# A change to a kernel

A Trainium2 kernel in raw Bass. Each change is traced through the code before it is run; then its result is given, and at the end why.

## The inputs

The reference program's inputs, by name, type and shape:

~~~text
x: float32 [16, 128, 512]
ctx_1024: float32 [16, 2048, 512]
L0_xattn_wq: float32 [512, 512]
L0_xattn_bq: float32 [512]
L0_xattn_wk: float32 [512, 512]
L0_xattn_bk: float32 [512]
L0_xattn_wv: float32 [512, 512]
L0_xattn_bv: float32 [512]
L0_xattn_wo: float32 [512, 512]
L0_xattn_bo: float32 [512]
L0_attn_in_proj_w: float32 [2048, 512]
L0_attn_conv_w: float32 [1024, 4]
L0_attn_conv_b: float32 [1024]
L0_attn_x_proj_w: float32 [64, 1024]
L0_attn_dt_proj_w: float32 [1024, 32]
L0_attn_dt_proj_b: float32 [1024]
L0_attn_A_log: float32 [1024, 16]
L0_attn_D: float32 [1024]
L0_attn_out_proj_w: float32 [512, 1024]
L0_attn_mlp_w1: float32 [2048, 512]
L0_attn_mlp_b1: float32 [2048]
L0_attn_mlp_w2: float32 [512, 2048]
L0_attn_mlp_b2: float32 [512]
L0_attn_norm1_w: float32 [512]
L0_ffn_cond: float32 [4, 2048, 256]
L0_ffn_mask: float32 [4, 2048]
L0_ffn_W_shared: float32 [512, 512]
L0_ffn_W_expert: float32 [512, 512]
L0_ffn_W_gate: float32 [512, 7]
L0_ffn_bias: float32 [512]
~~~

## The kernel

This version passes the check below. Parts that the changes do not touch are left out, as marked.

~~~python
from contextlib import ExitStack
import numpy as np
import concourse.bass as bass
from concourse import mybir
F32 = mybir.dt.float32
F32R = mybir.dt.float32r
ALU = mybir.AluOpType
ACT = mybir.ActivationFunctionType
AX = mybir.AxisListType
P = 128
LN_EPS = 1e-5
RMS_EPS = 1e-6
class Chain:
    def __init__(self, eng, sem):
        self.eng, self.sem, self.base, self.n = eng, sem, 0, 0
    def __call__(self, ins):
        self.n += 1
        ins.then_inc(self.sem, 1)
        self.eng.wait_ge(self.sem, self.base + self.n)
    def enter(self, i, per_iteration, before):
        self.base, self.n = i * per_iteration + before, 0
    def leave(self, per_iteration, iterations, before):
        assert self.n == per_iteration, (self.n, per_iteration)
        self.base, self.n = 0, before + per_iteration * iterations
def project_queries(nc, x, wq_t, bq, q_dram):
    batches, _, width = x.shape
    chunks = width // P
    group = 4
    steps = batches // group
    T = group * P
    with ExitStack() as ctx:
        def sb(name, shape, dt=F32):
            return ctx.enter_context(nc.sbuf_tensor(name, shape, dt))
        def sem(name):
            return ctx.enter_context(nc.semaphore(name))
# ... lines 36 to 58 left out
        q_v = q_dram.rearrange("(s b) p g t -> s p b g t", b=group)
        @block.sync
        def _(sp):
            sp.sem_inc(q_stored, 16)
# ... lines 63 to 65 left out
            def step(i, last):
                if not last:
# ... lines 68 to 71 left out
            with sp.Fori(0, steps - 1) as i:
                step(i, False)
            step(steps - 1, True)
# ... lines 75 to 83 left out
        def _(dve):
            chain = Chain(dve, dve_order)
            with dve.Fori(0, steps) as i:
                chain.enter(i, 2, 0)
# ... lines 88 to 90 left out
                chain(ins)
# ... lines 92 to 96 left out
                chain(dve.reciprocal(rstd[:], std[:]))
                for b in range(group):
                    ins = dve.tensor_scalar(xn[:, b, :], x_sb[:, b, :], moments[:, b, 0:1], rstd[:, b:b + 1],
                                            ALU.subtract, ALU.mult)
                ins.then_inc(xn_ready, 1)
            chain.leave(2, steps, 0)
        @block.scalar
        def _(act):
            act.wait_ge(ident_ready, 3)
            act.wait_ge(weights_loaded, 32)
            with act.Fori(0, steps) as i:
                act.wait_ge(moments_ready, i + 1)
                act.activation(std[:], moments[:, :, 1], ACT.Sqrt, bias=eps[:, 0:1]).then_inc(std_ready, 1)
                for b in range(group):
                    act.wait_ge(turned, i * group + b + 1)
                    act.copy(xn_t[:, :, b * P:(b + 1) * P],
# ... lines 113 to 119 left out
        def _(pe):
            pe.wait_ge(ident_ready, 3)
            pe.wait_ge(weights_loaded, 32)
            pe.sem_inc(xn_t_ready, 2)
            with pe.Fori(0, steps) as i:
# ... lines 125 to 127 left out
                    for k in range(chunks):
                        ins = pe.transpose(turned_ps[:, b % 2, k * P:(k + 1) * P],
                                           xn[:, b, k * P:(k + 1) * P], ident[:])
                    ins.then_inc(turned, 1)
                pe.wait_ge(xn_t_ready, (i + 1) * group + 2)
                for g in range(chunks):
                    if g >= 2:
                        pe.wait_ge(q_ready, i * chunks + g - 1)
                    for k in range(chunks):
                        ins = pe.matmul(q_ps[:, g % 2, :], wq[:, k, g * P:(g + 1) * P], xn_t[:, k, :],
                                        start=(k == 0), stop=(k == chunks - 1))
                    ins.then_inc(product_ready, 1)
def cross_attention(nc, ctx_t, wk_t, wv_t, bk, bv, q_dram, attn_dram, heads):
    batches, width, keys = ctx_t.shape
    chunks = width // P
    block_keys = 512
    blocks = keys // block_keys
    per_block = block_keys // P
    tiles = keys // P
    hd = width // heads
    row_tiles = P // hd
    scale = float(hd) ** -0.5
    queries = P
    assert heads == chunks * row_tiles and per_block == chunks and row_tiles == 4
    QW = chunks * queries
    k_per_batch = blocks * chunks
    max_units = blocks * chunks * 2
    exp_units = tiles * 2
    with ExitStack() as ctx:
        def sb(name, shape, dt=F32):
            return ctx.enter_context(nc.sbuf_tensor(name, shape, dt))
        def sem(name):
# ... lines 160 to 178 stand in the diff
        bk_sb, bv_sb = sb("bk_sb", [P, chunks]), sb("bv_sb", [P, chunks])
        scores = ctx.enter_context(nc.psum_tensor("scores", [P, chunks, QW], F32))
        proj = ctx.enter_context(nc.psum_tensor("proj", [P, 2, 512], F32))
        o_acc = ctx.enter_context(nc.psum_tensor("o_acc", [P, QW], F32))
# ... lines 183 to 189 stand in the diff
        k_hi_ready, k_lo_ready = sem("k_hi_ready"), sem("k_lo_ready")
        v_ready = sem("v_ready")
        max_scores = sem("max_scores")
# ... lines 193 to 237 stand in the diff
            pool.wait_ge(ident_ready, 1)
            pool.affine_select(out=ident[:], in_=ident[:], compare_op=ALU.not_equal, fill=1.0, base=0,
# ... lines 240 to 263 stand in the diff
                for s in range(blocks):
                    n = i * blocks + s
                    for g in range(chunks):
                        act.wait_ge(proj_ready, n * 2 * chunks + g + 1)
                        act.activation(k_hi[:, g, s * block_keys:(s + 1) * block_keys], proj[:, g % 2, :],
                                       ACT.Identity, bias=bk_sb[:, g:g + 1]).then_inc(k_hi_ready, 1)
# ... lines 270 to 289 stand in the diff
            dve.memset(q_lo[:].bitcast(mybir.dt.uint32), 0).then_inc(weights_split, 1)
            dve.wait_ge(weights_loaded, 32)
            for n, (hi, lo) in enumerate(((wk_hi, wk_lo), (wv_hi, wv_lo))):
# ... lines 293 to 306 stand in the diff
                for js, qs in diagonal:
                    ins = dve.tensor_copy(q_hi[js, :, qs], q_raw[js])
                ins.then_inc(q_split, 1)
                dve.wait_ge(q_split, i * 2 + 1)
                for js, qs in diagonal:
# ... lines 312 to 334 stand in the diff
                dve.wait_ge(pad_turned, i + 1)
# ... lines 336 to 365 stand in the diff
                steps = [(lhs(k), rhs(k)) for lhs, rhs in products for k in range(chunks)]
# ... lines 367 to 453 stand in the diff
    inner = w_out_t.shape[0]
    taps = conv_w.shape[2]
    rank = w_dt_t.shape[0]
    states = a_log.shape[2]
    chunks, inner_chunks = width // P, inner // P
    group = 2
    steps = batches // group
    T = group * seq
    pairs = inner_chunks // 2
    in_pairs = 2 * pairs
    SG = 2
    groups = states // SG
    units = groups * pairs
    rows = rank + 2 * states
    bc_slots = 4
    half = inner_chunks // 2
    assert seq == P and inner_chunks == 2 * chunks == 8 and 2 * rows == P and pairs == 4
    assert steps % 2 == 0 and rank % 32 == 0
    PE_OUT_LAST, PE_HEADS, PE_TURN, PE_IN, PE_X, PE_DT, PE_OUT = (0, 1), (3, 4), 6, 8, 19, (21, 23), (30, 31)
    ACT_SQUARES, ACT_RSTD, ACT_XN_T, ACT_IN, ACT_U, ACT_DBC, ACT_EXP, ACT_LOG = 5, 7, 8, 11, (14, 18), 21, (25, 27), (28, 30)
    DVE_SUM, DVE_X1, DVE_ZM, DVE_CONV, DVE_LOW = 2, 5, 6, 10, 20
    DVE_T, DVE_ONE_PLUS, DVE_DT, DVE_DT_U = (22, 24), (25, 27), (27, 29), 28
    with ExitStack() as ctx:
        def sb(name, shape, dt=F32):
            return ctx.enter_context(nc.sbuf_tensor(name, shape, dt))
        def psum(name, shape):
            return ctx.enter_context(nc.psum_tensor(name, shape, F32))
        def sem(name):
            return ctx.enter_context(nc.semaphore(name))
        wo = sb("b_wo", [P, chunks, width])
        w_in = sb("b_w_in", [P, chunks, 2 * inner])
        w_x = sb("b_w_x", [P, inner_chunks, 2, rows])
# ... lines 486 to 536 left out
        summed = sem("b_summed")
# ... lines 538 to 543 left out
        attn_v = attn_dram.rearrange("(s b) p g t -> s p b g t", b=group)
# ... lines 545 to 547 left out
        def run_steps(eng, front, body, finish):
            front(0, 0)
            body(0, 0, True, False)
            with eng.Fori(0, (steps - 2) // 2) as k:
# ... lines 552 to 556 left out
        def _(sp):
            sp.sem_inc(zm_stored, 32)
# ... lines 559 to 563 left out
            for part in range(2):
                cols = slice(part * inner, (part + 1) * inner)
                sp.dma_start(w_in[:, :, cols], w_in_v[:, :, cols]).then_inc((x_half_loaded, z_half_loaded)[part], 16)
                if part == 0:
# ... lines 568 to 576 left out
            def step(j, first, last):
                if not last:
# ... lines 579 to 582 left out
                if not first:
                    sp.wait_ge(zm_ready, j - 1)
                    sp.dma_start(zm_v[j - 2], mix[:]).then_inc(zm_stored, 16)
                if not last:
                    sp.wait_ge(x1_stored, (j + 1) * 16)
                    sp.dma_start(x1[:], x_v[j + 1]).then_inc(x_loaded, 16)
            step(0, True, False)
            step(1, True, False)
            with sp.Fori(2, steps - 1) as j:
                step(j, False, False)
            step(steps - 1, False, True)
# ... lines 594 to 600 left out
        def _(pool):
# ... lines 602 to 612 left out
            def body(i, par, first, last):
                for m in range(units):
# ... lines 615 to 619 left out
                    pool.wait_ge(summed, i * units + m + 1)
                    pool.tensor_tensor(
                        drive[:, m % 4], dt_u[:, 2 * p:2 * p + 2, :].unsqueeze(1).to_broadcast([P, SG, 2, T]),
                        bc[:, g % bc_slots, 0].unsqueeze(2).to_broadcast([P, SG, 2, T]), ALU.mult
# ... lines 624 to 626 left out
        def _(act):
            act.wait_ge(ready, 7)
            def take_squares(t):
                for b in range(group):
                    act.wait_ge(sum_ready, t * group + b + 1 + 2 * group)
                    act.activation(squares, mix[:, b, :].rearrange("p (c t) -> p c t", t=seq), ACT.Square, scale=float(width) ** -0.5,
# ... lines 633 to 636 left out
                act.activation(out_rstd[:], out_rstd[:], ACT.Exp, scale=-0.5).then_inc(out_rstd_ready, 1)
            def take_variance(j):
# ... lines 639 to 641 left out
                act.activation(rstd[:], rstd[:], ACT.Exp, scale=-0.5).then_inc(rstd_ready, 1)
            def take_turned(j):
                for b in range(group):
                    act.wait_ge(turned, j * group + b + 1)
                    act.copy(xn_t[:, :, b * P:(b + 1) * P],
                             work[:, b, :].rearrange("p (k t) -> p k t", t=P)).then_inc(xn_t_ready, 1)
            def take_in(j, par, n):
                act.wait_ge(in_ready, j * in_pairs + n + 1)
                if n < pairs:
                    act.wait_ge(conv_ready, j * pairs + n + 1)
                    act.copy(padded[:, n % 2, :, taps - 1:],
                             work[:, n % 2, :].rearrange("p (r t) -> p r t", t=seq)).then_inc(in_taken, 1)
                else:
# ... lines 655 to 657 left out
                    act.copy(gate[:, par, c:c + 2, :],
# ... lines 659 to 667 left out
            def take_dbc(j, par):
                act.wait_ge(dbc_product, j + 1)
                act.copy(dt_low[0:rank, :], work[0:rank, 0, 0:T])
                act.copy(dbc[:, par, :], work[:, 0, 0:T]).then_inc(dbc_ready, 1)
            def exp_of_abs(j, par, h):
# ... lines 673 to 677 left out
                act.activation(exp_neg[h], exp_neg[h], ACT.Exp, scale=-1.0).then_inc(exp_ready, 1)
# ... lines 679 to 681 left out
            def take_bc(i, g, which):
                act.wait_ge(bc_product, i * 2 * groups + 2 * g + which + 1)
                act.copy(bc[:, g % bc_slots, which], bc_ps[:, which, :].rearrange("p (s t) -> p s t", t=T)
                         ).then_inc(bc_ready, 1)
            def front(j, par):
# ... lines 687 to 702 left out
                act.activation(a_neg[:], a_neg[:], ACT.Exp, bias=0.0).then_inc(ready, 1)
                act.wait_ge(ready, 10)
            def body(i, par, first, last):
                j = i + 1
                for m in range(units):
# ... lines 708 to 711 left out
                    for s in range(SG):
                        for cc in range(2):
                            c = 2 * p + cc
                            ins = act.activation(
                                decay[:, m % 2, s, cc, :, 1:],
                                dt[:, par, c, :].rearrange("p (b t) -> p b t", t=seq)[:, :, 1:], ACT.Exp,
                                scale=a_neg[:, c, g * SG + s:g * SG + s + 1])
                    ins.then_inc(decay_ready, 1)
                    if m % pairs < 2 and not (last and g == groups - 1):
                        if not first or g > 2:
# ... lines 722 to 726 left out
                    if not first and m == ACT_SQUARES:
                        take_squares(i - 1)
                    if last:
# ... lines 730 to 746 left out
            act.sem_inc(bc_ready, 2)
            run_steps(act, front, body, lambda: take_squares(steps - 1))
        TAIL_LINKS, FRONT_LINKS, END_LINKS = 0, group + 1 + pairs * 2 * (taps - 1) + 2, pairs
        @block.vector
        def _(dve):
            chain = Chain(dve, dve_order)
            dve.sem_inc(scanned, 2)
            dve.sem_inc(conv_ready, 2)
            dve.sem_inc(y_ready, pairs)
            dve.sem_inc(sum_ready, 2 * group)
            dve.wait_ge(ready, 7)
            dve.tensor_tensor(selector[:], ident[:, 0:rows], ident[:, rows:2 * rows], ALU.add).then_inc(ready, 1)
            dve.wait_ge(heads_loaded, HEADS_LOADED)
            def add_heads(j, par):
                dve.wait_ge(x_loaded, j * 16 + 16)
                for b in range(group):
                    dve.wait_ge(o_ready, j * group + b + 1)
                    chain(dve.tensor_tensor(x1[:, b, :], work[:, b, :], x1[:, b, :], ALU.add))
                dve.tensor_tensor(x1[:], x1[:], bo_sb[:].unsqueeze(1).to_broadcast([P, group, width]),
                                  ALU.add).then_inc(x1_ready, 1)
# ... lines 767 to 769 left out
                chain(ins)
# ... lines 771 to 775 left out
                for b in range(group):
                    ins = dve.tensor_scalar(xn[:, par, b, :], x1[:, b, :], moments[:, b, 0:1], rstd[:, b:b + 1],
                                            ALU.subtract, ALU.mult)
                ins.then_inc(xn_ready, 1)
            def convolve(j, par, p):
                dve.wait_ge(in_taken, j * in_pairs + p + 1)
                for c in (2 * p, 2 * p + 1):
                    r = (c % 2) * group
                    out = u[:, par, c, :].rearrange("p (b t) -> p b t", t=seq)
                    for k in range(taps):
                        src = padded[:, p % 2, r:r + group, k:k + seq]
                        tap = conv_w_sb[:, c, k:k + 1]
                        if k == 0:
                            ins = dve.tensor_scalar(out, src, tap, None, ALU.mult)
                        else:
                            ins = dve.scalar_tensor_tensor(out, src, tap, out, ALU.mult, ALU.add)
                        if k < taps - 1:
                            chain(ins)
                ins.then_inc(conv_ready, 1)
            def take_low(j, par):
                dve.wait_ge(dbc_ready, j + 1)
                dve.tensor_tensor(dbc[rows:2 * rows, par, :], work[rows:2 * rows, 0, 0:T],
                                  dbc[rows:2 * rows, par, :].bitcast(F32), ALU.subtract).then_inc(low_ready, 1)
# ... lines 799 to 802 left out
            def add_one(j, h):
# ... lines 804 to 806 left out
                dve.tensor_scalar(one_plus, exp_neg[h], 1.0, None, ALU.add).then_inc(one_plus_ready, 1)
                dve.wait_ge(one_plus_ready, j * 4 + 2 * h + 1)
                dve.scalar_tensor_tensor(exp_neg[h], one_plus, -1.0, exp_neg[h], ALU.add,
                                         ALU.subtract).then_inc(one_plus_ready, 1)
            def make_dt(j, par, h):
                dve.wait_ge(log_ready, j * 2 + h + 1)
                part = by_row(dt[:, par, h * half:(h + 1) * half, :])
                chain(dve.scalar_tensor_tensor(part, part, 0.0, one_plus, ALU.max, ALU.add))
                dve.tensor_tensor(part, part, exp_neg[h], ALU.subtract).then_inc(dt_ready, 1)
            def make_dt_u(j, par, p):
                dve.wait_ge(dt_ready, j * 2 + p // 2 + 1)
                pair = slice(2 * p, 2 * p + 2)
                dve.tensor_tensor(dt_u[:, pair, :], dt[:, par, pair, :], u[:, par, pair, :],
                                  ALU.mult).then_inc(dt_u_ready, 1)
            def end_pair(i, par, p):
                dve.wait_ge(summed, i * units + (groups - 1) * pairs + p + 1 + 4)
                dve.wait_ge(gate_ready, i + 1)
                for cc in range(2):
                    c = 2 * p + cc
                    ins = dve.scalar_tensor_tensor(u[:, par, c, :], u[:, par, c, :], d_sb[:, c:c + 1],
                                                   y_ps[:, p, cc * T:(cc + 1) * T], ALU.mult, ALU.add)
                chain(ins)
                pair = slice(2 * p, 2 * p + 2)
                dve.tensor_tensor(gate[:, par, pair, :], u[:, par, pair, :], gate[:, par, pair, :],
                                  ALU.mult).then_inc(y_ready, 1)
            def add_input(t, par):
                dve.wait_ge(zm_stored, t * 16 + 32)
                for b in range(group):
                    dve.wait_ge(out_ready, t * group + b + 1)
                    dve.tensor_tensor(mix[:, b, :], work[:, b, :], xn[:, par, b, :], ALU.add).then_inc(sum_ready, 1)
            def normalise(t):
                dve.wait_ge(out_rstd_ready, t + 1)
                for b in range(group):
                    ins = dve.scalar_tensor_tensor(mix[:, b, :], mix[:, b, :], out_rstd[:, b:b + 1], norm_sb[:],
                                                   ALU.mult, ALU.mult)
                ins.then_inc(zm_ready, 1)
            def front(j, par):
                chain.base, chain.n = 0, 0
# ... lines 845 to 858 left out
                dve.tensor_scalar(a_neg[:], a_neg[:], -1.0, None, ALU.mult).then_inc(ready, 1)
                assert chain.n == FRONT_LINKS
            def body(i, par, first, last):
                j = i + 1
                done = FRONT_LINKS + (FRONT_LINKS + END_LINKS - 1)
                per_step = TAIL_LINKS + FRONT_LINKS + END_LINKS
                chain.base, chain.n = (FRONT_LINKS if first else (i - 1) * per_step + done), 0
                for m in range(units):
# ... lines 867 to 869 left out
                    if not first or m > 1:
                        dve.wait_ge(y_part, i * units + m - 1)
                    dve.tensor_tensor_scan(state[:, m % 2].rearrange("p n c t -> p (n c t)"),
                                           decay[:, m % 2].rearrange("p n c b t -> p (n c b t)"),
                                           drive[:, m % 4].rearrange("p n c t -> p (n c t)"),
                                           0.0, ALU.mult, ALU.add).then_inc(scanned, 1)
# ... lines 876 to 878 left out
                    dve.tensor_tensor(drive[:, m % 4], state[:, m % 2],
                                      bc[:, g % bc_slots, 1].unsqueeze(2).to_broadcast([P, SG, 2, T]),
                                      ALU.mult).then_inc(y_part, 1)
                    if m == 0 and not first:
                        end_pair(i - 1, 1 - par, pairs - 1)
                    if not first and m == DVE_SUM:
                        add_input(i - 1, 1 - par)
                    if not last and m == DVE_X1:
                        dve.wait_ge(sum_ready, (j + 1) * group)
                        add_heads(j, 1 - par)
                    if not first and m == DVE_ZM:
# ... lines 890 to 914 left out
        def _(pe):
            pe.sem_inc(summed, 4)
# ... lines 917 to 972 left out
            def project_out(i, par, p, last):
                pe.wait_ge(y_ready, (i + 1) * pairs + p + 1)
                if p == 0:
                    pe.wait_ge(t_taken, (i + (1 if last else 2)) * 2)
# ... lines 977 to 999 left out
            def body(i, par, first, last):
                j = i + 1
                for m in range(units):
# ... lines 1003 to 1009 left out
                    ins.then_inc(summed, 1)
# ... lines 1011 to 1033 left out
def feed_forward(nc, x1_dram, zm_dram, w1_t, b1, w2_t, b2, norm_w, w_gate, w_shared_t, w_expert_t, bias, out):
    batches, _, width = x1_dram.shape
    hidden = w2_t.shape[0]
    gates = w_gate.shape[1]
    chunks, hidden_chunks = width // P, hidden // P
# ... lines 1039 to 1043 left out
    with ExitStack() as ctx:
        def sb(name, shape, dt=F32):
            return ctx.enter_context(nc.sbuf_tensor(name, shape, dt))
        def psum(name, shape):
            return ctx.enter_context(nc.psum_tensor(name, shape, F32))
        def sem(name):
            return ctx.enter_context(nc.semaphore(name))
# ... lines 1051 to 1065 left out
        out_sb = sb("c_out_sb", [P, group, width])
# ... lines 1067 to 1089 left out
        def _(sp):
            sp.sem_inc(out_stored, 16)
# ... lines 1092 to 1102 left out
            def step(i, last):
# ... lines 1104 to 1109 left out
                sp.dma_start(out_v[i], out_sb[:]).then_inc(out_stored, 16)
# ... lines 1111 to 1155 left out
        def _(dve):
            chain = Chain(dve, dve_order)
            dve.sem_inc(ffn_taken, group)
# ... lines 1159 to 1163 left out
            with dve.Fori(0, steps) as i:
                chain.enter(i, links, 0)
                dve.wait_ge(zm_loaded, i * 16 + 16)
                for b in range(group):
                    dve.wait_ge(mlp_ready, i * group + b + 1)
                    chain(dve.tensor_tensor(mix[:, b, :], ring[:, b, :], zm[:, b, :], ALU.add))
                    dve.tensor_tensor(mix[:, b, :], mix[:, b, :], b2_sb[:], ALU.add).then_inc(mix_ready, 1)
# ... lines 1171 to 1177 left out
                dve.tensor_tensor(mix[:], mix[:], x1[:], ALU.add).then_inc(x2_ready, 1)
# ... lines 1179 to 1200 left out
                dve.tensor_scalar(neg_top[:], top[:, :, 0], -1.0, None, ALU.mult).then_inc(logits_ready, 1)
# ... lines 1202 to 1220 left out
        def _(pe):
            pe.sem_inc(turned_taken, 2)
# ... lines 1223 to 1264 left out
def perceiver_layer(nc, i, out):
    batches, seq, width = i["x"].shape
    heads_shape = (batches, P, width // P, seq)
    q_dram = nc.dram_tensor("q_scratch", heads_shape, F32).ap()
    attn_dram = nc.dram_tensor("attn_scratch", heads_shape, F32).ap()
    x1_dram = nc.dram_tensor("x1_scratch", (batches, seq, width), F32).ap()
# ... lines 1271 to 1309 left out
~~~

## The check

Each version is built for the chip and then run in the instruction-level simulator with its race detector on. The run must end, and the outputs must be finite and agree with the reference within bounds. A version can fail by a data race, a semaphore race, a deadlock, NaN or inf, wrong values, a read of memory that it has not written, or a refusal by the build. The simulator fills memory that was never written with NaN and refuses most reads of bytes that still belong to an earlier tile.

## Change 1, to the kernel above

~~~diff
--- before.py
+++ after.py
@@ -160,19 +160,19 @@
             return ctx.enter_context(nc.semaphore(name))
         wk_hi, wk_lo = sb("wk_hi", [P, chunks, width], F32R), sb("wk_lo", [P, chunks, width], F32R)
         wv_hi, wv_lo = sb("wv_hi", [P, chunks, width], F32R), sb("wv_lo", [P, chunks, width], F32R)
-        c_raw = sb("c_raw", [P, chunks, block_keys])
         c_hi = sb("c_hi", [P, 2, chunks, block_keys], F32R)
         c_lo = sb("c_lo", [P, 2, chunks, block_keys], F32R)
         k_hi, k_lo = sb("k_hi", [P, chunks, keys], F32R), sb("k_lo", [P, chunks, keys], F32R)
         v_sb = sb("v_sb", [P, tiles, width])
-        probs = sb("probs", [P, 2, 2, QW])
+        probs = sb("probs", [P, 4, 2, QW])
         prob_sums = sb("prob_sums", [P, chunks, QW])
-        q_raw = prob_sums[:, 0, :].rearrange("p (g q) -> p g q", q=queries)
         q_hi, q_lo = sb("q_hi", [P, chunks, QW], F32R), sb("q_lo", [P, chunks, QW], F32R)
         max_parts = sb("max_parts", [P, row_tiles, chunks, blocks])
         neg_max_pad = sb("neg_max_pad", [P, chunks * row_tiles, hd])
         neg_max = sb("neg_max", [P, QW], F32R)
+        neg_max_all = c_hi[:, 1]
         out_sb = sb("attn_out_sb", [P, chunks, queries])
+        q_raw = out_sb
         ident = sb("a_ident", [P, P])
         ident_r = sb("ident_r", [P, P], F32R)
         ones_f = sb("ones_f", [P, hd])
@@ -183,7 +183,7 @@
         misc = ctx.enter_context(nc.psum_tensor("misc", [P, QW], F32))
         weights_loaded, bias_loaded = sem("a_weights_loaded"), sem("a_bias_loaded")
         weights_split, ident_ready = sem("a_weights_split"), sem("a_ident_ready")
-        ctx_loaded = sem("ctx_loaded")
+        ctx_loaded = (sem("ctx_even_loaded"), sem("ctx_odd_loaded"))
         q_loaded, q_split = sem("q_loaded"), sem("q_split")
         c_hi_ready, c_lo_ready = sem("c_hi_ready"), sem("c_lo_ready")
         proj_ready = sem("proj_ready")
@@ -193,45 +193,59 @@
         max_taken = sem("max_taken")
         pad_ready, pad_turned, neg_max_ready = sem("pad_ready"), sem("pad_turned"), sem("neg_max_ready")
         scores_ready = sem("scores_ready")
+        shifted = sem("shifted")
         exp_done = sem("exp_done")
         pv_done = sem("pv_done")
-        summed = sem("summed")
+        even_summed, odd_summed = sem("even_summed"), sem("odd_summed")
+        neg_max_spread, neg_max_taken = sem("neg_max_spread"), sem("neg_max_taken")
         den_ready, attn_ready = sem("den_ready"), sem("attn_ready")
         attn_stored = sem("attn_stored")
         dve_order = sem("a_dve_order")
         block = ctx.enter_context(nc.Block())
-        ctx_v = ctx_t.rearrange("b (k p) s -> b p k s", p=P)
+        ctx_v = ctx_t.rearrange("b (k p) s -> b p k s", p=P).bitcast(F32R)
         @block.sync
         def _(sp):
             sp.sem_inc(attn_stored, 16)
             for n, w in enumerate((wk_t, wv_t)):
                 sp.dma_start(v_sb[:, n * chunks:(n + 1) * chunks, :],
                              w.rearrange("(k p) o -> p k o", p=P)).then_inc(weights_loaded, 16)
-            sp.dma_start(q_raw, q_dram[0]).then_inc(q_loaded, 16)
+            sp.dma_start(q_raw[:], q_dram[0]).then_inc(q_loaded, 16)
             sp.dma_start(bk_sb[:], bk).then_inc(bias_loaded, 16)
             sp.dma_start(bv_sb[:], bv).then_inc(bias_loaded, 16)
             def load(b, s):
-                sp.dma_start(c_raw[:], ctx_v[b, :, :, s * block_keys:(s + 1) * block_keys]
-                             ).then_inc(ctx_loaded, 16)
+                sp.dma_start(c_lo[:, s % 2], ctx_v[b, :, :, s * block_keys:(s + 1) * block_keys]
+                             ).then_inc(ctx_loaded[s % 2], 16)
             load(0, 0)
-            sp.wait_ge(c_lo_ready, 1)
             load(0, 1)
-            def batch(i, last):
-                for s in range(blocks - 2):
-                    sp.wait_ge(c_lo_ready, i * blocks + s + 2)
-                    load(i, s + 2)
-                if not last:
-                    for s in range(2):
-                        sp.wait_ge(c_lo_ready, i * blocks + blocks + s)
-                        load(i + 1, s)
-                    sp.wait_ge(den_ready, i + 1)
-                    sp.dma_start(q_raw, q_dram[i + 1]).then_inc(q_loaded, 16)
-                sp.wait_ge(attn_ready, i + 1)
-                sp.dma_start(attn_dram[i], out_sb[:]).then_inc(attn_stored, 16)
-            with sp.Fori(0, batches - 1) as i:
-                batch(i, False)
-            batch(batches - 1, True)
+            def batch(i, first, last):
+                for s in range(blocks):
+                    if s < 2 or not last:
+                        sp.wait_ge(proj_ready, (i * blocks + s + 1) * 2 * chunks)
+                        load(*((i, s + 2) if s < 2 else (i + 1, s - 2)))
+                    if s == 0 and not first:
+                        sp.wait_ge(attn_ready, i + 1)
+                        sp.dma_start(attn_dram[i - 1], out_sb[:]).then_inc(attn_stored, 16)
+                    if s == 1 and not last:
+                        if first:
+                            sp.wait_ge(q_split, 2)
+                        sp.wait_ge(attn_stored, (i + 1) * 16)
+                        sp.dma_start(q_raw[:], q_dram[i + 1]).then_inc(q_loaded, 16)
+            batch(0, True, False)
+            with sp.Fori(1, batches - 1) as i:
+                batch(i, False, False)
+            batch(batches - 1, False, True)
+            sp.wait_ge(attn_ready, batches + 1)
+            sp.dma_start(attn_dram[batches - 1], out_sb[:]).then_inc(attn_stored, 16)
             sp.wait_ge(attn_stored, 16 * (batches + 1))
+        def add_up(eng, done, i, t, pair):
+            part, new = prob_sums[:, 2 * pair:2 * pair + 2, :], probs[:, (2 * t + pair) % 4]
+            eng.wait_ge(exp_done, i * exp_units + 2 * t + pair + 1)
+            if t == 0:
+                eng.wait_ge(den_ready, i + 1)
+                eng.tensor_copy(part, new).then_inc(done, 1)
+            else:
+                eng.wait_ge(done, i * tiles + t + 2)
+                eng.tensor_tensor(part, part, new, ALU.add).then_inc(done, 1)
         @block.gpsimd
         def _(pool):
             pool.memset(ident[:], 0.0).then_inc(ident_ready, 1)
@@ -240,24 +254,22 @@
                                pattern=[[-1, P]], channel_multiplier=1).then_inc(ident_ready, 1)
             pool.memset(neg_max_pad[:], 0.0).then_inc(ident_ready, 1)
             pool.memset(ones_f[:], 1.0).then_inc(ident_ready, 1)
-            def low_part(n, s, block_before=None):
-                pool.wait_ge(ctx_loaded, (n + 1) * 16)
+            pool.sem_inc(odd_summed, 2)
+            def low_part(n, s):
                 pool.wait_ge(c_hi_ready, n + 1)
-                if block_before is not None:
-                    pool.wait_ge(proj_ready, (block_before + 1) * 2 * chunks)
-                pool.tensor_tensor(c_lo[:, s % 2], c_raw[:], c_hi[:, s % 2].bitcast(F32),
+                pool.tensor_tensor(c_lo[:, s % 2], c_lo[:, s % 2].bitcast(F32), c_hi[:, s % 2].bitcast(F32),
                                    ALU.subtract).then_inc(c_lo_ready, 1)
             low_part(0, 0)
-            low_part(1, 1)
             def batch(i, last):
-                for s in range(blocks if not last else blocks - 2):
-                    low_part(i * blocks + s + 2, s, i * blocks + s)
+                for s in range(blocks if not last else blocks - 1):
+                    low_part(i * blocks + s + 1, s + 1)
+                for t in range(tiles):
+                    add_up(pool, odd_summed, i, t, 1)
             with pool.Fori(0, batches - 1) as i:
                 batch(i, False)
             batch(batches - 1, True)
         @block.scalar
         def _(act):
-            act.sem_inc(exp_done, 2)
             act.sem_inc(v_ready, chunks)
             act.wait_ge(bias_loaded, 32)
             def batch(i):
@@ -270,20 +282,21 @@
                     for r in range(per_block):
                         act.wait_ge(proj_ready, n * 2 * chunks + chunks + r + 1)
                         act.copy(v_sb[:, s * per_block + r, :], proj[:, r % 2, :]).then_inc(v_ready, 1)
+                for g in range(chunks):
+                    act.wait_ge(neg_max_spread, i * chunks + g + 1)
+                    act.copy(neg_max_all[:, g, :], proj[:, g % 2, :]).then_inc(neg_max_taken, 1)
                 for u in range(exp_units):
-                    pair = u % 2
-                    act.wait_ge(scores_ready, i * exp_units + u + 1)
-                    act.wait_ge(pv_done, i * exp_units + u + 1)
-                    act.wait_ge(summed, i * exp_units + u + 1)
-                    act.activation(probs[:, pair], scores[:, 2 * pair:2 * pair + 2, :], ACT.Exp,
-                                   scale=scale).then_inc(exp_done, 1)
+                    act.wait_ge(shifted, i * exp_units + u + 1 + 2)
+                    act.activation(probs[:, u % 4], probs[:, u % 4], ACT.Exp, scale=scale).then_inc(exp_done, 1)
             with act.Fori(0, batches) as i:
                 batch(i)
         @block.vector
         def _(dve):
             chain = Chain(dve, dve_order)
             dve.sem_inc(max_taken, 2)
-            dve.sem_inc(summed, 2)
+            dve.sem_inc(shifted, 2)
+            dve.sem_inc(even_summed, 2)
+            dve.sem_inc(attn_ready, 1)
             dve.wait_ge(ident_ready, 4)
             dve.tensor_copy(ident_r[:], ident[:])
             dve.memset(q_hi[:].bitcast(mybir.dt.uint32), 0)
@@ -293,14 +306,11 @@
                 raw = v_sb[:, n * chunks:(n + 1) * chunks, :]
                 chain(dve.tensor_copy(hi[:], raw))
                 dve.tensor_tensor(lo[:], raw, hi[:].bitcast(F32), ALU.subtract).then_inc(weights_split, 1)
-            def high_part(n, s, block_before=None):
-                dve.wait_ge(ctx_loaded, (n + 1) * 16)
-                if block_before is not None:
-                    dve.wait_ge(proj_ready, (block_before + 1) * 2 * chunks)
-                dve.tensor_copy(c_hi[:, s % 2], c_raw[:]).then_inc(c_hi_ready, 1)
+            def high_part(i, s):
+                dve.wait_ge(ctx_loaded[s % 2], (i * (blocks // 2) + s // 2 + 1) * 16)
+                dve.tensor_copy(c_hi[:, s % 2], c_lo[:, s % 2].bitcast(F32)).then_inc(c_hi_ready, 1)
             high_part(0, 0)
-            high_part(1, 1)
-            def batch(i, last):
+            def split_queries(i):
                 dve.wait_ge(q_loaded, i * 16 + 16)
                 diagonal = [(slice(j * hd, (j + 1) * hd), slice(j * queries, (j + 1) * queries))
                             for j in range(row_tiles)]
@@ -312,23 +322,41 @@
                     ins = dve.tensor_tensor(q_lo[js, :, qs], q_raw[js], q_hi[js, :, qs].bitcast(F32),
                                             ALU.subtract)
                 ins.then_inc(q_split, 1)
+            def k_low(n, s, g):
+                cols = slice(s * block_keys, (s + 1) * block_keys)
+                dve.wait_ge(k_hi_ready, n * chunks + g + 1)
+                dve.scalar_tensor_tensor(k_lo[:, g, cols], proj[:, g % 2, :], bk_sb[:, g:g + 1],
+                                         k_hi[:, g, cols].bitcast(F32), ALU.add,
+                                         ALU.subtract).then_inc(k_lo_ready, 1)
+            def reduce_max(i, s, g):
+                for pair in range(2):
+                    u = (s * chunks + g) * 2 + pair
+                    dve.wait_ge(max_scores, i * max_units + u + 1)
+                    dve.tensor_reduce(max_parts[:, 2 * pair:2 * pair + 2, g, s],
+                                      scores[:, 2 * pair:2 * pair + 2, :], AX.X,
+                                      ALU.max).then_inc(max_taken, 1)
+            def divide(i):
+                dve.wait_ge(den_ready, i + 2)
+                dve.wait_ge(attn_stored, (i + 1) * 16)
+                chain(dve.reciprocal(out_sb[:], misc[:].rearrange("p (g q) -> p g q", q=queries)))
+                chain(dve.tensor_tensor(out_sb[:], o_acc[:].rearrange("p (g q) -> p g q", q=queries),
+                                        out_sb[:], ALU.mult))
+                dve.tensor_tensor(out_sb[:], out_sb[:], bv_sb[:].unsqueeze(2).to_broadcast([P, chunks, queries]),
+                                  ALU.add).then_inc(attn_ready, 1)
+            def batch(i, first, last):
+                split_queries(i)
                 for s in range(blocks):
                     n = i * blocks + s
-                    cols = slice(s * block_keys, (s + 1) * block_keys)
+                    k_low(n, s, 0)
                     for g in range(chunks):
-                        dve.wait_ge(k_hi_ready, n * chunks + g + 1)
-                        dve.scalar_tensor_tensor(k_lo[:, g, cols], proj[:, g % 2, :], bk_sb[:, g:g + 1],
-                                                 k_hi[:, g, cols].bitcast(F32), ALU.add,
-                                                 ALU.subtract).then_inc(k_lo_ready, 1)
-                    for g in range(chunks):
-                        for pair in range(2):
-                            u = (s * chunks + g) * 2 + pair
-                            dve.wait_ge(max_scores, i * max_units + u + 1)
-                            dve.tensor_reduce(max_parts[:, 2 * pair:2 * pair + 2, g, s],
-                                              scores[:, 2 * pair:2 * pair + 2, :], AX.X,
-                                              ALU.max).then_inc(max_taken, 1)
-                    if s < blocks - 2 or not last:
-                        high_part(n + 2, s, n)
+                        if g + 1 < chunks:
+                            k_low(n, s, g + 1)
+                        else:
+                            if s < blocks - 1 or not last:
+                                high_part(i, s + 1)
+                        reduce_max(i, s, g)
+                    if s == 0 and not first:
+                        divide(i - 1)
                 dve.wait_ge(max_taken, (i + 1) * max_units + 2)
                 dve.tensor_reduce(neg_max_pad[:, :, 0], max_parts[:].rearrange("p j g s -> p (j g) s"),
                                   AX.X, ALU.max, negate=True).then_inc(pad_ready, 1)
@@ -336,30 +364,28 @@
                 dve.tensor_copy(neg_max[:], misc[:]).then_inc(neg_max_ready, 1)
                 for u in range(exp_units):
                     t, pair = u // 2, u % 2
-                    part = prob_sums[:, 2 * pair:2 * pair + 2, :]
-                    new = probs[:, pair]
-                    dve.wait_ge(exp_done, i * exp_units + u + 1 + 2)
                     if t == 0:
-                        dve.tensor_copy(part, new).then_inc(summed, 1)
-                    else:
-                        dve.wait_ge(summed, i * exp_units + u - 1 + 2)
-                        dve.tensor_tensor(part, part, new, ALU.add).then_inc(summed, 1)
-                dve.wait_ge(den_ready, i + 1)
-                dve.wait_ge(attn_stored, (i + 1) * 16)
-                chain(dve.reciprocal(out_sb[:], misc[:].rearrange("p (g q) -> p g q", q=queries)))
-                chain(dve.tensor_tensor(out_sb[:], o_acc[:].rearrange("p (g q) -> p g q", q=queries),
-                                        out_sb[:], ALU.mult))
-                dve.tensor_tensor(out_sb[:], out_sb[:], bv_sb[:].unsqueeze(2).to_broadcast([P, chunks, queries]),
-                                  ALU.add).then_inc(attn_ready, 1)
+                        dve.wait_ge(neg_max_taken, i * chunks + 2 * pair + 2)
+                    dve.wait_ge(scores_ready, i * exp_units + u + 1)
+                    dve.wait_ge(pv_done, i * exp_units + u + 1)
+                    dve.wait_ge(odd_summed if pair else even_summed, i * tiles + t + 1)
+                    dve.tensor_tensor(probs[:, u % 4], scores[:, 2 * pair:2 * pair + 2, :],
+                                      neg_max_all[:, 2 * pair:2 * pair + 2, :].bitcast(F32), ALU.add).then_inc(shifted, 1)
+                    if pair == 1 and t > 0:
+                        add_up(dve, even_summed, i, t - 1, 0)
+                add_up(dve, even_summed, i, tiles - 1, 0)
+            batch(0, True, False)
             before = chain.n
-            with dve.Fori(0, batches - 1) as i:
-                chain.enter(i, 2, before)
-                batch(i, False)
-            chain.leave(2, batches - 1, before)
-            batch(batches - 1, True)
+            with dve.Fori(1, batches - 1) as i:
+                chain.enter(i - 1, 2, before)
+                batch(i, False, False)
+            chain.leave(2, batches - 2, before)
+            batch(batches - 1, False, True)
+            divide(batches - 1)
         @block.tensor
         def _(pe):
-            pe.sem_inc(pv_done, 2)
+            pe.sem_inc(pv_done, 4)
+            pe.sem_inc(den_ready, 1)
             pe.wait_ge(ident_ready, 4)
             pe.wait_ge(weights_split, 3)
             def project(out, products):
@@ -367,87 +393,128 @@
                 for m, (lhs, rhs) in enumerate(steps):
                     ins = pe.matmul(out, lhs, rhs, start=(m == 0), stop=(m == len(steps) - 1))
                 ins.then_inc(proj_ready, 1)
-            def batch(i):
-                for s in range(blocks):
-                    n, slot = i * blocks + s, s % 2
+            def project_k(i, s, g):
+                n, slot = i * blocks + s, s % 2
+                if g == 0:
                     pe.wait_ge(c_hi_ready, n + 1)
                     pe.wait_ge(c_lo_ready, n + 1)
-                    for g in range(chunks):
-                        if g < 2:
-                            pe.wait_ge(v_ready, n * chunks + g + 3)
-                        else:
-                            pe.wait_ge(k_lo_ready, n * chunks + g - 1)
-                        gs = slice(g * P, (g + 1) * P)
-                        project(proj[:, g % 2, :], [
-                            (lambda k: wk_hi[:, k, gs], lambda k: c_hi[:, slot, k, :]),
-                            (lambda k: wk_lo[:, k, gs], lambda k: c_hi[:, slot, k, :]),
-                            (lambda k: wk_hi[:, k, gs], lambda k: c_lo[:, slot, k, :])])
-                    for r in range(per_block):
-                        if r < 2:
-                            pe.wait_ge(k_lo_ready, n * chunks + r + 3)
-                        else:
-                            pe.wait_ge(v_ready, n * chunks + r - 1 + chunks)
-                        rs = slice(r * P, (r + 1) * P)
-                        project(proj[:, r % 2, :], [
-                            (lambda k: c_hi[:, slot, k, rs], lambda k: wv_hi[:, k, :]),
-                            (lambda k: c_hi[:, slot, k, rs], lambda k: wv_lo[:, k, :]),
-                            (lambda k: c_lo[:, slot, k, rs], lambda k: wv_hi[:, k, :])])
-                        if s == 0 and r == 0:
-                            pe.wait_ge(q_split, i * 2 + 2)
-                            pe.wait_ge(exp_done, i * exp_units + 2)
-                        for pair in range(2):
-                            u = (s * chunks + r) * 2 + pair
-                            pe.wait_ge(max_taken, i * max_units + u + 1)
-                            for j in (2 * pair, 2 * pair + 1):
-                                ins = pe.matmul(scores[:, j, :], q_hi[:, r, j * queries:(j + 1) * queries],
-                                                k_hi[:, r, s * block_keys:(s + 1) * block_keys],
-                                                start=True, stop=True)
-                            ins.then_inc(max_scores, 1)
+                if g < 2:
+                    pe.wait_ge(v_ready, n * chunks + g + 3)
+                else:
+                    pe.wait_ge(k_lo_ready, n * chunks + g - 1)
+                gs = slice(g * P, (g + 1) * P)
+                project(proj[:, g % 2, :], [
+                    (lambda k: wk_hi[:, k, gs], lambda k: c_hi[:, slot, k, :]),
+                    (lambda k: wk_lo[:, k, gs], lambda k: c_hi[:, slot, k, :]),
+                    (lambda k: wk_hi[:, k, gs], lambda k: c_lo[:, slot, k, :])])
+            def project_v(i, s, r):
+                n, slot = i * blocks + s, s % 2
+                if r < 2:
+                    pe.wait_ge(k_lo_ready, n * chunks + r + 3)
+                else:
+                    pe.wait_ge(v_ready, n * chunks + r - 1 + chunks)
+                rs = slice(r * P, (r + 1) * P)
+                project(proj[:, r % 2, :], [
+                    (lambda k: c_hi[:, slot, k, rs], lambda k: wv_hi[:, k, :]),
+                    (lambda k: c_hi[:, slot, k, rs], lambda k: wv_lo[:, k, :]),
+                    (lambda k: c_lo[:, slot, k, rs], lambda k: wv_hi[:, k, :])])
+            def score_for_max(i, s, g):
+                if s == 0 and g == 0:
+                    pe.wait_ge(q_split, i * 2 + 2)
+                    pe.wait_ge(shifted, i * exp_units + 2)
+                pe.wait_ge(k_hi_ready, (i * blocks + s) * chunks + g + 1)
+                for pair in range(2):
+                    u = (s * chunks + g) * 2 + pair
+                    pe.wait_ge(max_taken, i * max_units + u + 1)
+                    for j in (2 * pair, 2 * pair + 1):
+                        ins = pe.matmul(scores[:, j, :], q_hi[:, g, j * queries:(j + 1) * queries],
+                                        k_hi[:, g, s * block_keys:(s + 1) * block_keys],
+                                        start=True, stop=True)
+                    ins.then_inc(max_scores, 1)
+            def turn_neg_max(i):
                 pe.wait_ge(pad_ready, i + 1)
                 for j in range(row_tiles):
                     ins = pe.transpose(misc[:, j * P:(j + 1) * P],
                                        neg_max_pad[:, j * chunks:(j + 1) * chunks, :].rearrange(
                                            "p g d -> p (g d)"), ident[:])
                 ins.then_inc(pad_turned, 1)
-                pe.wait_ge(neg_max_ready, i + 1)
-                def score_unit(u):
-                    t, pair = u // 2, u % 2
-                    ts = slice(t * P, (t + 1) * P)
-                    pe.wait_ge(exp_done, i * exp_units + u + 1)
-                    for g in (2 * pair, 2 * pair + 1):
-                        pe.matmul(scores[:, g, :], ident_r[:, g * hd:g * hd + 1].to_broadcast([P, P]),
-                                  neg_max[:], start=True, stop=False)
-                        for step, (lhs, rhs) in enumerate(((k_hi, q_hi), (k_lo, q_hi), (k_hi, q_lo))):
-                            ins = pe.matmul(scores[:, g, :], lhs[:, g, ts], rhs[:, g, :], start=False,
-                                            stop=(step == 2))
-                    ins.then_inc(scores_ready, 1)
-                def values(u):
-                    t, pair = u // 2, u % 2
-                    pe.wait_ge(exp_done, i * exp_units + u + 1 + 2)
-                    for g in (2 * pair, 2 * pair + 1):
-                        for j in range(row_tiles):
-                            h = g * row_tiles + j
-                            ins = pe.matmul(o_acc[j * hd:(j + 1) * hd, g * queries:(g + 1) * queries],
-                                            v_sb[:, t, h * hd:(h + 1) * hd],
-                                            probs[:, pair, g % 2, j * queries:(j + 1) * queries],
-                                            start=(u == 0 and g == 0), stop=(t == tiles - 1),
-                                            skip_group_check=True, tile_position=(0, j * hd))
-                    ins.then_inc(pv_done, 1)
-                for u in range(exp_units):
-                    score_unit(u)
-                    if u == 1:
-                        pe.wait_ge(v_ready, (i + 1) * k_per_batch + chunks)
-                    if u >= 1:
-                        values(u - 1)
-                values(exp_units - 1)
-                pe.wait_ge(summed, (i + 1) * exp_units + 2)
+            def spread_neg_max(i, g):
+                if g == 0:
+                    pe.wait_ge(neg_max_ready, i + 1)
+                if g < 2:
+                    pe.wait_ge(v_ready, (i + 1) * k_per_batch + g + chunks - 1)
+                else:
+                    pe.wait_ge(neg_max_taken, i * chunks + g - 1)
+                pe.matmul(proj[:, g % 2, :], ident_r[:, g * hd:g * hd + 1].to_broadcast([P, P]), neg_max[:],
+                          start=True, stop=True).then_inc(neg_max_spread, 1)
+            def score_unit(i, u):
+                t, pair = u // 2, u % 2
+                ts = slice(t * P, (t + 1) * P)
+                if u == 0:
+                    pe.wait_ge(max_taken, (i + 1) * max_units + 2)
+                pe.wait_ge(shifted, i * exp_units + u + 1)
+                for g in (2 * pair, 2 * pair + 1):
+                    for step, (lhs, rhs) in enumerate(((k_hi, q_hi), (k_lo, q_hi), (k_hi, q_lo))):
+                        ins = pe.matmul(scores[:, g, :], lhs[:, g, ts], rhs[:, g, :], start=(step == 0),
+                                        stop=(step == 2))
+                ins.then_inc(scores_ready, 1)
+            def values(i, u):
+                t, pair = u // 2, u % 2
+                if u == 0:
+                    pe.wait_ge(attn_ready, i + 1)
+                    pe.wait_ge(v_ready, (i + 1) * k_per_batch + chunks)
+                pe.wait_ge(exp_done, i * exp_units + u + 1)
+                for g in (2 * pair, 2 * pair + 1):
+                    for j in range(row_tiles):
+                        h = g * row_tiles + j
+                        ins = pe.matmul(o_acc[j * hd:(j + 1) * hd, g * queries:(g + 1) * queries],
+                                        v_sb[:, t, h * hd:(h + 1) * hd],
+                                        probs[:, u % 4, g % 2, j * queries:(j + 1) * queries],
+                                        start=(u == 0 and g == 0), stop=(t == tiles - 1),
+                                        skip_group_check=True, tile_position=(0, j * hd))
+                ins.then_inc(pv_done, 1)
+            def sum_over_keys(i):
+                pe.wait_ge(even_summed, (i + 1) * tiles + 2)
+                pe.wait_ge(odd_summed, (i + 1) * tiles + 2)
                 for j in range(row_tiles):
                     ins = pe.matmul(misc[j * hd:(j + 1) * hd, :], ones_f[:],
                                     prob_sums[:, :, j * queries:(j + 1) * queries],
                                     start=True, stop=True, tile_position=(0, j * hd))
                 ins.then_inc(den_ready, 1)
-            with pe.Fori(0, batches) as i:
-                batch(i)
+            def batch(i, first):
+                for s in range(blocks):
+                    project_k(i, s, 0)
+                    if s == 0 and not first:
+                        for u in range(exp_units - LAG, exp_units):
+                            values(i - 1, u)
+                    project_k(i, s, 1)
+                    if s == 0 and not first:
+                        sum_over_keys(i - 1)
+                    score_for_max(i, s, 0)
+                    for g in range(2, chunks):
+                        project_k(i, s, g)
+                        score_for_max(i, s, g - 1)
+                    project_v(i, s, 0)
+                    score_for_max(i, s, chunks - 1)
+                    project_v(i, s, 1)
+                    project_v(i, s, 2)
+                    if s == blocks - 1:
+                        turn_neg_max(i)
+                    project_v(i, s, 3)
+                for u in range(exp_units):
+                    score_unit(i, u)
+                    if u < 2:
+                        for g in (2 * u, 2 * u + 1):
+                            spread_neg_max(i, g)
+                    if u >= LAG:
+                        values(i, u - LAG)
+            LAG = 2
+            batch(0, True)
+            with pe.Fori(1, batches) as i:
+                batch(i, False)
+            for u in range(exp_units - LAG, exp_units):
+                values(batches - 1, u)
+            sum_over_keys(batches - 1)
 def mamba(nc, x, attn_dram, wo_t, bo, w_in_t, conv_w, conv_b, w_x_t, w_dt_t, dt_b, a_log, d_skip,
           w_out_t, norm_w, x1_dram, zm_dram):
     batches, seq, width = x.shape
~~~

### Trace

1. Hunks in order.
- Buffers: `c_raw` goes. `probs` becomes `[P, 4, 2, QW]`. `q_raw` aliases `out_sb`, and `neg_max_all` aliases `c_hi[:, 1]`.
- Semaphores: `ctx_loaded` becomes an even/odd pair. `shifted`, `even_summed`, `odd_summed`, `neg_max_spread` and `neg_max_taken` are new.
- Sync: `ctx_v` is bitcast to F32R, loads land in `c_lo`, and the store of batch i-1 moves into batch i.
- Pool: low part in place, plus `add_up` on odd pairs.
- Act: copies the spread maxima, then does Exp in place in `probs`.
- DVE: maxima and K low parts interleaved, `divide` delayed, score shift, even sums.
- PE: reordered, with `LAG = 2`.

2. Shapes. The load indices imply `blocks` = 4, so `keys` = 2048, `tiles` = 16, `exp_units` = 32, `max_units` = 32 and `k_per_batch` = 16. Removing `c_raw` frees 4*512*4 = 8192 bytes per partition; `probs` grows from 8192 to 16384. Net growth is zero. PSUM stays at 4+2+1+1 = 8 banks.

3. Do the two context slots stay ordered? `load` of block n+2 waits for `proj_ready` >= 8(n+1), so all of PE's reads of that slot are complete. `high_part` waits on its parity: block 2 of batch i needs (2i+2)*16, and block 4 (the next batch's block 0) needs (2i+3)*16. Pool waits for `c_hi_ready` before writing over the raw `c_lo`, so DVE's read of it is finished. `high_part(i, s + 1)` overwrites the slot of block s-1, but `k_low(n, s, 3)` has already passed, which puts PE beyond block s-1. The slots are ordered.

4. Can the interleave stop? PE runs k0, k1, score0, k2, score1, k3, score2, v0, score3, v1, v2, v3. DVE runs low0, low1, max0, low2, max1, low3, max2, high, max3. k2 needs `k_lo_ready` 4n+1 (low0), k3 needs 4n+2, v0 needs 4n+3 and v1 needs 4n+4. score1 needs max0, which DVE reaches without k2. score3 needs max2, reached after k3. At s=3 `turn_neg_max` needs max3, while the preceding high part needs only a load released by block 2. No cycle appears.

5. Is `neg_max_all` safe in `c_hi[:, 1]`? Its last projection reader is v3 of block 3, and `spread_neg_max` follows that on PE. Spread g=0 waits for `v_ready` 16(i+1)+3, exactly V tile 2 released from proj slot 0; g=1 waits for +4. g=2 and g=3 wait for `neg_max_taken` 4i+1 and 4i+2. DVE waits for 4i+2 or 4i+4 before its first read per pair. The next overwrite is DVE's own `high_part` of block 1 in the next batch, after its shift reads. This closes.

6. Probability ring. The shift of unit u waits for `scores_ready` 32i+u+1, and for `pv_done` 32i+u+1 from an initial 4, which means values of u-4. It also waits for `even_summed` or `odd_summed` 16i+t+1 from an initial 2, which means the add of t-2. Slot u%4 was last used by u-4, so both readers are covered. Exp waits for `shifted` 32i+u+3 from an initial 2, the shift of u. Score unit u waits for u+1, the shift of u-2, which frees the same banks. Units 0, 16 and 31 fit the same arithmetic. PE reaches values(u-2) after scoring u, and the shift of u needs only values(u-4), so no deadlock arises.

7. `prob_sums`: t=0 waits for `den_ready` i+1, with an initial 1; `add_up` at t waits for 16i+t+2, its own t-1. `sum_over_keys(i)` waits for 16(i+1)+2 on both. The reader of one batch and the writers of the next are ordered.

8. `q_raw` and `out_sb`. In batch 0 the second query load waits for `q_split` 2. In batch 1 sync stores batch 0 after `attn_ready` 2, then waits for `attn_stored` 32, then loads the queries of batch 2. `split_queries(i)` precedes `divide(i - 1)`. PE needs `q_split` 2i+2 before the max scores that DVE awaits, so the split's reads are ordered before `divide` writes. The final wait reaches `attn_ready` batches+1 and `attn_stored` 16(batches+1), matching the increments.

9. PSUM reuse. `o_acc` unit 0 waits for `attn_ready` i+1, which is `divide(i - 1)`. `misc` is turned at s=3, after DVE's divide, since `pad_ready` follows it on DVE. `score_for_max` waits for `shifted` 32i+2, all units of the previous batch. Chain counts: batch 0 adds no links, each loop trip adds two, `leave` uses batches-2, and the two final divides continue the count. These close.

10. New operands. The shift has one PSUM and one SBUF input, which DVE may read. Pool's `add_up` touches SBUF only. Act copies PSUM to SBUF.

11. The new DMA remains: `sp.dma_start(c_lo[:, s % 2], ctx_v[...])`. `c_lo` is declared F32R, and `ctx_v` ends in `.bitcast(F32R)`. Does matching both sides make this a plain copy? The Trainium skill's page "DMA: Bandwidth & Descriptors" says that a float32r source is taken as float32, so a transfer whose destination is float32r always counts as a cast. It says that casting belongs to the GpSimd software path only and that this split is enforced at build time. The source bitcast therefore does not help: float32 meets a float32r destination on the sync queue. The old destination `c_raw` was plain F32, so the old load did not meet this rule. The other DMAs printed in this function go to `v_sb`, `q_raw`, `bk_sb` and `bv_sb`, all F32.

12. Weighing: the semaphore counts, slots and banks traced all close. The remaining fault is the F32R destination on a hardware-generated DMA. It would be met at `load(0, 0)` while the kernel is built, before any schedule matters. The forecast is a refusal by the build. The doubt is whether the builder treats two sides both labelled F32R as equal; if it does, the traced ordering supports a pass.

Verdict before the run: the build refuses it (chance of passing: 36 in 100).

### Result

The version was refused by the build.

~~~text
ValueError: only gpsimd can initiate dmas that cast (dtypes that differ, or float32r to float32r), but attempted to cast in_=AP(tensor=DRamTensorHandle(name='in_ctx', shape=VecI64([16, 512, 2048]), dtype=dt.float32r, base_partition=0, manual_sbuf_range=None, manual_base_name=None, donated_from=None), offset=0, ap=[[2048, 128], [262144, 4], [1, 512]], const_val=None, runtime_checks=(), dep_tracking_offset=None) to out=AP(tensor=SBTensorHandle(name='c_lo', shape=VecI64([128, 2, 4, 512]), dtype=dt.float32r, base_partition=0, manual_sbuf_range=None, manual_base_name=None, donated_from=None), offset=0, ap=[[4096, 128], [512, 4], [1, 512]], const_val=None, runtime_checks=(), dep_tracking_offset=None)
  line 1340, in perceiver_layer: cross_attention(nc, i["ctx"], i["xattn_wk"], i["xattn_wv"], i["xattn_bk"], i["xattn_bv"], q_dram, attn_dram,
  line 206, in cross_attention: @block.sync
  line 218, in _: load(0, 0)
  line 216, in load: sp.dma_start(c_lo[:, s % 2], ctx_v[b, :, :, s * block_keys:(s + 1) * block_keys]
~~~

## Trying a fix

Step 11 already found this fault. The message's `in_` is `in_ctx` and its `out` is `c_lo`, both `dt.float32r`, at `load(0, 0)`. A neutral type on both sides supplies a plain byte copy; `uint32` already serves the memsets of `q_hi` and `q_lo`.

~~~diff
--- before.py
+++ after.py
@@ -203,5 +203,5 @@
         dve_order = sem("a_dve_order")
         block = ctx.enter_context(nc.Block())
-        ctx_v = ctx_t.rearrange("b (k p) s -> b p k s", p=P).bitcast(F32R)
+        ctx_v = ctx_t.rearrange("b (k p) s -> b p k s", p=P).bitcast(mybir.dt.uint32)
         @block.sync
         def _(sp):
@@ -214,5 +214,5 @@
             sp.dma_start(bv_sb[:], bv).then_inc(bias_loaded, 16)
             def load(b, s):
-                sp.dma_start(c_lo[:, s % 2], ctx_v[b, :, :, s * block_keys:(s + 1) * block_keys]
+                sp.dma_start(c_lo[:, s % 2].bitcast(mybir.dt.uint32), ctx_v[b, :, :, s * block_keys:(s + 1) * block_keys]
                              ).then_inc(ctx_loaded[s % 2], 16)
             load(0, 0)
~~~

Both sides become `uint32`, so the transfer casts nothing and moves the same 4-byte words; `high_part` and `low_part` still read them as F32. Sizes, counts and waits stay as they were. The remaining risk is a build rule on what may write memory that an F32R matmul reads, or a schedule fault that the refusal hid. The traced counts close, which favours a pass. Chance of passing: 72 in 100.

The patched version was refused by the build.

~~~text
DOES NOT COMPILE: [INTERNAL_ERROR] [NCC_INLA001] Unhandled exception with message: === BIR verification failed ===
Reason: Instruction output is consumed by FP32r matmult I-2007 but is not rounded to FP32r
Instruction: I-268
Opcode: DMACopy
Instruction Source: (DMACopy: I-268)Source Kernel "kernel:"File "kernel.py",line 216
Output index: 0
Argument AP:
Access Pattern: [[4096,128],[512,4],[1,512]]
Offset: 0
Memory Location: {c_lo}@SB<0,65664>(128x16384)#Internal DebugInfo: <c_lo||[128, 2, 4, 512]>
[cut]
~~~

### A second try, on top of the first

The first fault is gone, but the patch fell short: `uint32` satisfied the queue rule, and the verifier then met that DMA, `I-268` at line 216. Its output in `{c_lo}` is "consumed by FP32r matmult I-2007 but is not rounded to FP32r"; the rest is cut. Raw context may not land in `c_lo`, and a rounding DMA would lose the low part. A repair needs F32 space. The printed buffers leave under 1 KiB per partition, while `probs` holds 16384 bytes, exactly two blocks. It carries probabilities from the shifts until PE's last `values` in the next batch. So unit 0's shift must await `low_part` of the next block 0, `c_lo_ready` 4i+5, and the load of the next block 1 must await `pv_done` 32(i+1)+4 and both sums at 16(i+1)+2.

~~~diff
--- before.py
+++ after.py
@@ -166,4 +166,5 @@
         v_sb = sb("v_sb", [P, tiles, width])
         probs = sb("probs", [P, 4, 2, QW])
+        c_raw = probs[:].rearrange("p (s a) b q -> p s (a b) q", a=2)
         prob_sums = sb("prob_sums", [P, chunks, QW])
         q_hi, q_lo = sb("q_hi", [P, chunks, QW], F32R), sb("q_lo", [P, chunks, QW], F32R)
@@ -203,5 +204,5 @@
         dve_order = sem("a_dve_order")
         block = ctx.enter_context(nc.Block())
-        ctx_v = ctx_t.rearrange("b (k p) s -> b p k s", p=P).bitcast(mybir.dt.uint32)
+        ctx_v = ctx_t.rearrange("b (k p) s -> b p k s", p=P)
         @block.sync
         def _(sp):
@@ -214,5 +215,5 @@
             sp.dma_start(bv_sb[:], bv).then_inc(bias_loaded, 16)
             def load(b, s):
-                sp.dma_start(c_lo[:, s % 2].bitcast(mybir.dt.uint32), ctx_v[b, :, :, s * block_keys:(s + 1) * block_keys]
+                sp.dma_start(c_raw[:, s % 2], ctx_v[b, :, :, s * block_keys:(s + 1) * block_keys]
                              ).then_inc(ctx_loaded[s % 2], 16)
             load(0, 0)
@@ -222,4 +223,8 @@
                     if s < 2 or not last:
                         sp.wait_ge(proj_ready, (i * blocks + s + 1) * 2 * chunks)
+                        if s == blocks - 1:
+                            sp.wait_ge(pv_done, (i + 1) * exp_units + 4)
+                            sp.wait_ge(even_summed, (i + 1) * tiles + 2)
+                            sp.wait_ge(odd_summed, (i + 1) * tiles + 2)
                         load(*((i, s + 2) if s < 2 else (i + 1, s - 2)))
                     if s == 0 and not first:
@@ -258,5 +263,5 @@
             def low_part(n, s):
                 pool.wait_ge(c_hi_ready, n + 1)
-                pool.tensor_tensor(c_lo[:, s % 2], c_lo[:, s % 2].bitcast(F32), c_hi[:, s % 2].bitcast(F32),
+                pool.tensor_tensor(c_lo[:, s % 2], c_raw[:, s % 2], c_hi[:, s % 2].bitcast(F32),
                                    ALU.subtract).then_inc(c_lo_ready, 1)
             low_part(0, 0)
@@ -309,5 +314,5 @@
             def high_part(i, s):
                 dve.wait_ge(ctx_loaded[s % 2], (i * (blocks // 2) + s // 2 + 1) * 16)
-                dve.tensor_copy(c_hi[:, s % 2], c_lo[:, s % 2].bitcast(F32)).then_inc(c_hi_ready, 1)
+                dve.tensor_copy(c_hi[:, s % 2], c_raw[:, s % 2]).then_inc(c_hi_ready, 1)
             high_part(0, 0)
             def split_queries(i):
@@ -366,4 +371,6 @@
                     t, pair = u // 2, u % 2
                     if t == 0:
+                        if u == 0 and not last:
+                            dve.wait_ge(c_lo_ready, (i + 1) * blocks + 1)
                         dve.wait_ge(neg_max_taken, i * chunks + 2 * pair + 2)
                     dve.wait_ge(scores_ready, i * exp_units + u + 1)
~~~

Only Pool's F32R subtraction now writes `c_lo`, and no space is added. Block 2's load follows the old sums through `proj_ready`; block 3's slot is free before `scores_ready`. PE's last `values` need only block 0 of the next batch, so the delayed load of block 1 should close no cycle. Risks are the shared `probs` bytes, a wrong count and faults still hidden behind the refusal. They weigh moderately against a pass. Chance of passing: 74 in 100.

The patched version passed the check.

The pass confirms both causes for the check: with no DMA writing `c_lo`, neither refusal returns. The patched version was not run on a chip. The patch cures the fault for the check, and its waits guard the shared bytes, though no run tested any of them alone. It gives up raw context in place in `c_lo` and the load of the next batch's block 1 ahead of the last `values`.

## Why change 1 failed

The deciding rule stands in the Trainium skill's page "DMA: Bandwidth & Descriptors": a float32r source is read as float32, so a float32r destination always casts, and a cast must be issued from GpSimd. Before the change, the sync queue loaded F32 data into the F32 tensor `c_raw`.

The refusal hid a second rule of the build. Here a load of a kernel input, whose output an FP32r matmul consumes, must round it to FP32r. A DMA that moves the words unchanged does not, even though Pool's subtraction overwrites them before PE reads `c_lo`. The old `c_raw` kept this rule as well: only compute instructions filled `c_hi` and `c_lo`.

On a chip. The build refuses this version, so no program exists and nothing reaches a chip.

The trace in hindsight. The forecast was right. Step 11 decided it. The message settles the doubt left in step 12, whether two sides labelled F32R count as equal: "float32r to float32r" is a cast. The shape in the message, 2048 keys, confirms step 2's `blocks` = 4. One inventory is false: step 11 says "The other DMAs printed in this function go to `v_sb`, `q_raw`, `bk_sb` and `bv_sb`". The stores from `out_sb` go to `attn_dram`, F32 on both sides. Step 12's "The remaining fault" was not the last: the first try exposed the verifier's rule on rounding. Recounted, the semaphore targets, slots, space and eight banks in steps 2 to 9 agree with the code. The patched version ran with most of those orderings unchanged, but not with the context loads into `c_lo` of step 3.

To carry over. When a change points a DMA on the sync queue at an F32R tensor, check the destination dtype first: a bitcast of the source to F32R still leaves a cast, which only GpSimd may issue. For a load of a kernel input, as here, viewing both sides as another type does not help where an F32R matmul reads the tensor: land the raw data in F32 space and let a compute instruction write the F32R tensor.
